# A change to a kernel

A Trainium2 kernel in raw Bass. Each change is traced through the code before it is run; then its result is given, and at the end why.

## The inputs

The reference program's inputs, by name, type and shape:

~~~text
L0_attn_a_x: float32 [8, 256, 128]
L0_attn_a_in_proj_w: float32 [512, 128]
L0_attn_a_in_proj_b: float32 [512]
L0_attn_a_conv_w: float32 [256, 1, 4]
L0_attn_a_conv_b: float32 [256]
L0_attn_a_x_proj_w: float32 [40, 256]
L0_attn_a_dt_proj_w: float32 [256, 8]
L0_attn_a_dt_proj_b: float32 [256]
L0_attn_a_A_log: float32 [256, 16]
L0_attn_a_D_param: float32 [256]
L0_attn_a_out_proj_w: float32 [128, 256]
L0_attn_a_out_proj_b: float32 [128]
L0_attn_b_W: float32 [384, 128]
L0_attn_b_b: float32 [384]
L0_ffn_w_qr: float32 [4, 128]
L0_ffn_w_kvr: float32 [4, 128]
L0_ffn_w_q: float32 [4, 512, 128]
L0_ffn_w_kv: float32 [4, 1024, 128]
L0_ffn_w_out: float32 [4, 128, 512]
L0_ffn_null_kv: float32 [2, 4, 8, 1, 64]
L0_ffn_null_token: float32 [1, 1, 128]
L1_attn_a_W_qk: float32 [128, 128]
L1_attn_a_W_v: float32 [128, 128]
L1_attn_a_alibi_slope: float32 [1]
L1_attn_b_w_attn: float32 [384, 128]
L1_attn_b_w_proj: float32 [128, 128]
L1_ffn_W_r: float32 [128, 128]
L1_ffn_W_k: float32 [128, 128]
L1_ffn_W_v: float32 [128, 128]
L1_ffn_mu_r: float32 [128]
L1_ffn_mu_k: float32 [128]
L2_attn_a_Wq: float32 [128, 128]
L2_attn_a_bq: float32 [128]
L2_attn_a_Wk: float32 [128, 128]
L2_attn_a_bk: float32 [128]
L2_attn_a_Wv: float32 [128, 128]
L2_attn_a_bv: float32 [128]
L2_attn_a_Wo: float32 [128, 128]
L2_attn_a_bo: float32 [128]
L2_attn_a_R: float32 [8, 8]
L2_attn_b_Wq: float32 [128, 128]
L2_attn_b_bq: float32 [128]
L2_attn_b_Wk: float32 [128, 128]
L2_attn_b_bk: float32 [128]
L2_ffn_router_w: float32 [128, 8]
L2_ffn_router_b: float32 [8]
L2_ffn_w1: float32 [8, 128, 512]
L2_ffn_b1: float32 [8, 512]
L2_ffn_w2: float32 [8, 512, 128]
L2_ffn_b2: float32 [8, 128]
L2_ffn_ow1: float32 [128, 512]
L2_ffn_ob1: float32 [512]
L2_ffn_ow2: float32 [512, 128]
L2_ffn_ob2: float32 [128]
L3_attn_a_Wq: float32 [1024, 128]
L3_attn_a_bq: float32 [1024]
L3_attn_a_Wk: float32 [1024, 128]
L3_attn_a_bk: float32 [1024]
L3_attn_a_Wv: float32 [1024, 128]
L3_attn_a_bv: float32 [1024]
L3_attn_a_Wo: float32 [128, 1024]
L3_attn_a_bo: float32 [128]
L3_attn_b_Wq: float32 [128, 128]
L3_attn_b_Wk: float32 [128, 128]
L3_attn_b_Wv: float32 [128, 128]
L3_attn_b_Wo: float32 [128, 128]
L3_ffn_in_proj_w: float32 [4, 384, 128]
L3_ffn_in_proj_b: float32 [4, 384]
L3_ffn_out_proj_w: float32 [4, 128, 128]
L3_ffn_out_proj_b: float32 [4, 128]
L3_ffn_ln1_w: float32 [4, 128]
L3_ffn_ln1_b: float32 [4, 128]
L3_ffn_lin1_w: float32 [4, 512, 128]
L3_ffn_lin1_b: float32 [4, 512]
L3_ffn_lin2_w: float32 [4, 128, 512]
L3_ffn_lin2_b: float32 [4, 128]
L3_ffn_ln2_w: float32 [4, 128]
L3_ffn_ln2_b: float32 [4, 128]
L3_ffn_gate_w: float32 [4, 128]
L3_ffn_gate_b: float32 [4]
~~~

## The kernel

This version passes the check below. Parts that the changes do not touch are left out, as marked.

~~~python
from contextlib import ExitStack
import concourse.bass as bass
import numpy as np
from concourse import mybir
F32 = mybir.dt.float32
BF16 = mybir.dt.bfloat16
ALU = mybir.AluOpType
ACT = mybir.ActivationFunctionType
AX_X = mybir.AxisListType.X
P = 128
B, T, D = 8, 256, 128
TT = T // P
NT = B * TT
# ... lines 14 to 20 left out
    def __init__(self, nc, name):
        self.nc, self.name, self.stack, self.sems = nc, name, ExitStack(), []
    def sb(self, name, shape, dt=F32):
        return self.stack.enter_context(self.nc.sbuf_tensor(f"{self.name}_{name}", shape, dt))
    def ps(self, name, shape, dt=F32):
        return self.stack.enter_context(self.nc.psum_tensor(f"{self.name}_{name}", shape, dt))
    def sem(self, name):
        s = self.nc.alloc_semaphore(f"{self.name}_{name}")
        self.sems.append(s)
        return s
# ... lines 31 to 37 left out
class Steps:
    def __init__(self, eng, sem):
        self.eng, self.sem, self.n = eng, sem, 0
    def mark(self, ins):
        self.n += 1
        ins.then_inc(self.sem, 1)
# ... lines 44 to 48 left out
    def restart(self):
# ... lines 50 to 56 stand in the diff
        veps = st.sb("veps", [P, NT])
        rstd = st.sb("rstd", [P, NT])
        hTp = st.ps("hTp", [P, 4, 512])
        stats_done, aggr_done, veps_done = st.sem("stats"), st.sem("aggr"), st.sem("veps")
        rstd_done, h_done, turned = st.sem("rstd"), st.sem("h"), st.sem("turned")
        loaded = st.sem("loaded")
        with nc.Block() as block:
            if big is not None:
                which, iota = big
                @block.sync
                def _(sp):
# ... lines 68 to 70 left out
                    sp.dma_start(g.BIG[:, half:width], g.a[which][:, half:width]).then_inc(loaded, 16)
# ... lines 72 to 87 stand in the diff
            def _(pool):
# ... lines 89 to 97 stand in the diff
                        .then_inc(rstd_done, 1)
# ... lines 99 to 105 stand in the diff
            def _(act):
# ... lines 107 to 110 left out
    def __init__(self):
        self.at, self.n, self.parts = {}, 0, []
# ... lines 113 to 125 left out
class SlotPlan:
    H, HD, HP, NC = 16, 8, 4, 4
# ... lines 128 to 130 left out
    def __init__(self, units, early, late, extra, mask=None, first=(), maxima=True):
        self.units, self.U, self.mask = units, units * self.NC, mask
        self.lag = 1 if mask is None else 2
        self.steps = range(-1, self.U + extra)
        self.tables = early, late
        self.keys, self.queries, self.masked = self.KEYS[mask], self.QUERIES[mask], self.MASKED.get(mask)
        self.n = [hi - lo for lo, hi in self.queries]
        self.width = sum(self.n)
        self.first = list(first) + [("qk", 0), ("v", 0)]
        order = self.first[:]
        for u in self.steps:
            order += self.early(u)
            if maxima and u + 1 < self.U:
                order.append(("m", u + 1))
            order += self.late(u)
        self.number = {item: n for n, item in enumerate(order)}
# ... lines 147 to 162 left out
        return self.pair(4 * u + 4, p)
# ... lines 164 to 169 stand in the diff
    def __init__(self, st):
        self.zeroed = st.sem("zeroed")
        self.v_zeroed = st.sem("v_zeroed")
        self.qk_first = [st.sem(f"qk_first{c}") for c in range(4)]
        self.cut = st.sem("cut")
        self.x_mm = st.sem("x_mm")
        self.x_used = st.sem("x_used")
        self.stored = st.sem("stored")
        self.qk_in = st.sem("qk_in")
        self.scored = st.sem("scored")
        self.maxed = st.sem("maxed")
        self.st_mm = st.sem("st_mm")
        self.expd = st.sem("expd")
        self.masked = st.sem("masked")
        self.pv = st.sem("pv")
        self.oc_cp = st.sem("oc_cp")
        self.turned = st.sem("turned")
        self.recip = st.sem("recip")
# ... lines 188 to 228 stand in the diff
class SlotBuffers:
    def __init__(self, st, a):
        self.qk = st.sb("qk", [P, 2, 2, a.NC, T])
        self.pk = st.sb("pk", [P, 2, 2, T])
        self.qA = st.sb("qA", [P, 2, T])
        self.v = st.sb("v", [P, 2, TT, a.H, 32])
        self.negm = st.sb("negm", [P, 2, TT, P])
        self.sT = st.sb("sT", [P, a.lag + 1, a.HP, TT * a.n[0]])
        self.oc = st.sb("oc", [P, 2, T])
        self.rden = st.sb("rden", [P, 2, TT, a.HP])
        self.o = st.sb("o", [P, 2, TT, D])
        self.oT = st.sb("oT", [P, T])
        self.R = st.ps("R", [P, 6, 512])
        self.X = st.ps("X", [P, 512])
        self.OB = st.ps("OB", [P, 512])
        self.sems = SlotSems(st)
def slot_setup_pool(pool, a, b):
    pool.memset(b.negm[:], 0.0).then_inc(b.sems.zeroed, 1)
    pool.memset(b.qk[:, 1, 0, :, :], 0.0).then_inc(b.sems.zeroed, 1)
# ... lines 248 to 314 left out
def slot_scores_pe(pe, g, a, b, u):
# ... lines 316 to 322 left out
    S = [b.R[:, a.scores_at(u, h // 2), :][:, h % 2, :] for h in range(a.HP)]
# ... lines 324 to 411 left out
        ins = pool.affine_select(out=m[:, :, 0:P], in_=m[:, :, 0:P], compare_op=ALU.is_ge, fill=0.0, base=0,
                                 pattern=[[0, 2 * TT], [1, P]], channel_multiplier=-1)
# ... lines 414 to 421 left out
def slot_max_dve(dve, a, b, u, p):
    s = b.sems
    dve.wait_ge(s.scored, 2 * u + p + 1)
    S = b.R[:, a.scores_at(u, p), :]
    at = slice(64 * p + a.HD, 64 * p + a.HD + 33, 32)
    if a.mask is None:
        ins = dve.tensor_reduce(b.negm[:, u % 2, :, at].rearrange("p t h -> p h t"),
                                S.rearrange("p h (t k) -> p h t k", t=TT), AX_X, ALU.max, negate=True)
# ... lines 430 to 440 left out
def slot_norm_dve(dve, a, b, j):
# ... lines 442 to 447 left out
    dve.tensor_tensor(b.o[:, r % 2, :, 32 * c:32 * (c + 1)].rearrange("p t (h e) -> p t h e", h=a.HP),
# ... lines 449 to 467 stand in the diff
        with nc.Block() as block:
            @block.sync
            def _(sp):
                for r in range(B):
# ... lines 472 to 491 stand in the diff
# ... lines 492 to 519 left out
            def _(act):
# ... lines 521 to 536 left out
                for u in a.steps:
# ... lines 538 to 544 left out
                    for item in a.late(u):
# ... lines 546 to 556 stand in the diff
# ... lines 557 to 568 left out
                    if 0 <= j < U:
                        r, c = divmod(j, NC)
                        if c == 0 and r >= 2:
                            if project:
                                dve.wait_ge(s.x_mm, a.number[("t", r - 2)] + 1)
# ... lines 574 to 583 stand in the diff
                 "high_copied", "high_masked", "pv", "oc_cp", "turned", "den", "recip", "o_norm")
        (self.zeroed, self.v_zeroed, self.x_mm, self.x_used, self.bent, self.phi, self.stored, self.qk_in, self.scored,
         self.low_masked, self.high_copied, self.high_masked, self.pv, self.oc_cp, self.turned, self.den, self.recip,
         self.o_norm) = [st.sem(n) for n in names]
        self.qk_first = [st.sem(f"qk_first{c}") for c in range(4)]
class LinearBuffers:
    def __init__(self, st, a):
        self.qk = st.sb("qk", [P, 2, 2, a.NC, T])
        self.pk = st.sb("pk", [P, 2, 2 * T])
        self.ex = st.sb("ex", [P, 2 * T])
        self.v = st.sb("v", [P, 2, TT, a.H, 32])
        self.sT = st.sb("sT", [P, a.lag + 1, a.HP, TT * a.n[0]])
        self.oc = st.sb("oc", [P, 2, T])
        self.rden = st.sb("rden", [P, 2, TT, a.HP])
        self.o = st.sb("o", [P, 2, TT, D])
        self.oT = st.sb("oT", [P, T])
        self.S = st.ps("S", [P, a.HP, 512])
        self.X = st.ps("X", [P, 512])
# ... lines 602 to 608 stand in the diff
    U, NC, HP = a.U, a.NC, a.HP
    scratch = nc.dram_tensor(f"{name}_scratch", (2, P, 2 * T), F32).ap()
# ... lines 611 to 617 stand in the diff
            return t[:, 2 * p:2 * p + 2, :].rearrange("p h (k q) -> p (h k) q", k=TT)[:, :, 0:P]
        with nc.Block() as block:
            @block.sync
            def _(sp):
                for r in range(B):
# ... lines 623 to 636 left out
                    if r >= 2:
                        sp.wait_ge(s.scored, 2 * NC * (r - 1))
                    of = scratch[r % 2].rearrange("(c h e) (n t) -> h e n c t", c=NC, h=HP, n=2)
                    for h in range(HP):
# ... lines 641 to 657 stand in the diff
# ... lines 658 to 759 left out
            def _(dve):
# ... lines 761 to 773 left out
                def norm(j):
# ... lines 775 to 783 left out
                    dve.tensor_tensor(b.o[:, r % 2, :, 32 * c:32 * (c + 1)].rearrange("p t (h e) -> p t h e", h=HP),
# ... lines 785 to 795 stand in the diff
                    for what, r in a.early(u):
                        if what == "y":
                            dve.wait_ge(s.x_mm, a.number[("y", r)] + 1)
                            xb = g.x[:, TT * r:TT * r + TT, :]
                            dve.tensor_tensor(xb, xb, b.X[:, 0:T].rearrange("p (t d) -> p t d", t=TT), ALU.add)\
                               .then_inc(s.x_used, 1)
                    if 0 <= u < U:
                        mask_low(u)
                    if 0 <= u - a.lag < U:
                        norm(u - a.lag)
# ... lines 806 to 816 stand in the diff
    a = SlotPlan(UNITS, early, late, 14)
    U, NC = a.U, a.NC
    scale = a.HD ** -0.5
    scratch = nc.dram_tensor(f"{name}_scratch", (2, P, 2 * T), F32).ap()
    with Stage(nc, name) as st:
# ... lines 822 to 829 left out
# ... lines 830 to 836 stand in the diff
# ... lines 837 to 845 left out
        stats = st.sb("stats", [P, 2, TT, 6])
        mv = st.sb("mv", [P, 2, TT, 2])
        veps = st.sb("veps", [P, 2, TT])
        rstd = st.sb("rstd", [P, 2, TT])
# ... lines 850 to 870 left out
        def at_step(u, c, rel):
            r = u // NC + rel
            return r if u % NC == c and 0 <= r < UNITS else None
        with nc.Block() as block:
            @block.sync
            def _(sp):
# ... lines 877 to 890 left out
                for r in range(UNITS):
# ... lines 892 to 896 left out
                    if r + 2 < UNITS:
                        sp.wait_ge(s.x_mm, max(a.number[("v", r)], a.number[("qk", r)]) + 1)
                        sp.wait_ge(s.x_used, a.number[("qk", r)] + 1)
# ... lines 900 to 909 stand in the diff
                    pool.wait_ge(veps_done, count)
                    pool.tensor_tensor(rstd[:, n, :], veps[:, n, :], g.neg_half[:, 0:TT], ALU.pow)\
                        .then_inc(rstd_ready, 1)
                moments = 0
                scaled = 0
                for u in a.steps:
# ... lines 916 to 935 left out
                    if (r := at_step(u, 1, -3)) is not None:
# ... lines 937 to 939 left out
# ... lines 940 to 945 stand in the diff
# ... lines 946 to 1006 left out
            def _(act):
# ... lines 1008 to 1038 left out
                for u in a.steps:
# ... lines 1040 to 1046 left out
                    for item in a.late(u):
# ... lines 1048 to 1060 stand in the diff
                    of = masked if k else lg
# ... lines 1062 to 1100 left out
                for u in a.steps:
# ... lines 1102 to 1143 left out
                    if (r := at_step(u, 1, -3)) is not None:
                        dve.wait_ge(rstd_ready, powers)
# ... lines 1146 to 1148 left out
                        ins.then_inc(r2_norm, 1)
                    if (r := at_step(u, 2, -3)) is not None:
                        dve.wait_ge(r2_scaled, 2 * r + 2)
# ... lines 1152 to 1158 stand in the diff
    scale = HD ** -0.5
    FRONT, TURN, PV, PROJ = 2, 2, 3, 4
# ... lines 1161 to 1166 left out
    number = {item: n for n, item in enumerate(item for u in steps for item in fronts(u) + projected(u))}
    with Stage(nc, name) as st:
# ... lines 1169 to 1178 left out
        S = st.ps("S", [P, 2, 2, 512])
        PT = st.ps("PT", [P, 2, 512])
        O = st.ps("O", [P, 512])
        X = st.ps("X", [P, 512])
# ... lines 1183 to 1188 stand in the diff
            def _(pool):
                pool.tensor_tensor(g.x[:], g.x[:], g.w("L3a_bo").unsqueeze(1).to_broadcast([P, NT, D]), ALU.add)\
                    .then_inc(bo_added, 1)
                for u in range(U):
                    pool.wait_ge(recip, u + 1)
# ... lines 1194 to 1199 stand in the diff
                    n = number[item]
                    if n:
                        pe.wait_ge(x_used, n)
                for u in steps:
                    if 0 <= u < U:
                        pe.wait_ge(x_used, number[("qk", u)] + 1)
# ... lines 1206 to 1289 left out
            def _(dve):
                dve.wait_ge(bias, 1)
                for u in steps:
# ... lines 1293 to 1311 left out
                    for item in projected(u):
# ... lines 1313 to 1315 left out
                        dve.wait_ge(x_mm, number[item] + 1)
# ... lines 1317 to 1322 stand in the diff
        d = st.sb("d", [P, 2, C])
# ... lines 1324 to 1330 left out
        (mu_ready, diff, mixed_k, mixed_r, k_mm, relu, squared, r_mm, v_mm, sig, multiplied, added) = [
            st.sem(n) for n in ("mu_ready", "diff", "mixed_k", "mixed_r", "k_mm", "relu", "squared", "r_mm",
                                "v_mm", "sig", "multiplied", "added")]
# ... lines 1334 to 1396 left out
def kernel_attention_stage(nc, g, name):
    C = 512
    H, HD = 16, 8
    inv = HD ** -0.5
    with Stage(nc, name) as st:
# ... lines 1402 to 1422 left out
        with nc.Block() as block:
# ... lines 1424 to 1524 left out
            def _(dve):
# ... lines 1526 to 1548 left out
                for j in range(8 + 2):
# ... lines 1550 to 1552 left out
                    if n >= 0:
                        dve.wait_ge(y_mm, n + 1)
                        xb = g.x[:, TT * n:TT * n + TT, :]
                        dve.tensor_tensor(xb, xb, Y[:, 0:T].rearrange("p (t n) -> p t n", t=TT), ALU.add)\
                           .then_inc(y_add, 1)
# ... lines 1558 to 1564 stand in the diff
# ... lines 1565 to 1569 left out
    with Stage(nc, name) as st:
# ... lines 1571 to 1581 left out
        bufT = st.sb("bufT", [P, NS])
# ... lines 1583 to 1586 left out
# ... lines 1587 to 1593 stand in the diff
            HT = sr.ps("HT", [P, 4, C])
            loaded, turned, hT_cp, steps_done, logits, onehot_ready, counted = [
                sr.sem(n) for n in ("loaded", "h_turned", "hT_cp", "steps", "logits", "onehot", "counted")]
            with nc.Block() as block:
                @block.sync
                def _(sp):
# ... lines 1600 to 1605 left out
                    sp.wait_ge(cleared, 1)
                    sp.dma_start(sent.rearrange("(k p) d -> p k d", p=P), bufT[:].rearrange("p (k d) -> p k d", d=D))\
                      .then_inc(sent_zero, 16)
                    if big is not None:
# ... lines 1610 to 1619 stand in the diff
# ... lines 1620 to 1638 left out
                        act.activation(g.hT[:, r * T:(r + 1) * T], HT[:, r % 4, 0:T], ACT.Copy).then_inc(hT_cp, 1)
# ... lines 1640 to 1651 stand in the diff
                                             g.w("moe_rb").unsqueeze(1).to_broadcast([P, NT, E]), ALU.add))
# ... lines 1653 to 1675 left out
        with Stage(nc, name + "e") as se:
            H = se.ps("H", [P, 2, C])
# ... lines 1678 to 1856 left out
def alibi_attention_stage(nc, g, name):
    scale = D ** -0.5
    with Stage(nc, name) as st:
# ... lines 1860 to 1869 left out
        S = st.ps("S", [P, 2, 512])
# ... lines 1871 to 2295 left out
class RoutedPlan:
    G, NB = 4, 4
    UNITS = 4 * B
    GROUPS = UNITS // NB
    TAIL = 5
    def __init__(self):
        self.steps = []
        for i in range(self.UNITS + self.TAIL):
            items = []
            if i == 0:
                items += self.front(0, "gather") + self.front(0, "q") + self.front(0, "k")
            if i < self.UNITS:
                items.append(("v", i))
                nxt = i // self.NB + 1
                if nxt < self.GROUPS and i % self.NB:
                    items += self.front(nxt, ("gather", "q", "k")[i % self.NB - 1])
            if 0 <= i - 1 < self.UNITS:
                items.append(("turn", i - 1))
            self.steps.append(items)
        self.number = {item: n for n, item in enumerate(item for s in self.steps for item in s)}
# ... lines 2316 to 2318 left out
    def unit(self, i):
# ... lines 2320 to 2326 stand in the diff
    wq, wk, wv, wo = g.big("r_wq"), g.big("r_wk"), g.big("r_wv"), g.big("r_wo")
    with Stage(nc, name) as st:
        sig = st.sb("sig", [P, TT, B, 2 * G])
        slot = st.sb("slot", [P, TT, B, 2 * G])
        rcount = st.sb("rcount", [P, TT, B])
# ... lines 2332 to 2338 stand in the diff
            best = sr.sb("best", [ROWS, 8])
            mask_kv = sr.sb("mask_kv", [ROWS, T])
            mask = sr.sb("mask", [ROWS, T])
# ... lines 2342 to 2353 left out
            with nc.Block() as block:
# ... lines 2355 to 2364 left out
                def _(pool):
# ... lines 2366 to 2372 stand in the diff
                    for r in range(B + 1):
# ... lines 2374 to 2409 left out
                    act.activation(nw[:].rearrange("h s d -> h (s d)"), NW[0:H, :], ACT.Copy)
# ... lines 2411 to 2422 stand in the diff
# ... lines 2423 to 2447 left out
        with Stage(nc, name + "a") as sa:
# ... lines 2449 to 2465 left out
            S = sa.ps("S", [P, 2, 512])
            PT = sa.ps("PT", [P, 512])
# ... lines 2468 to 2473 stand in the diff
# ... lines 2474 to 2477 left out
            with nc.Block() as block:
# ... lines 2479 to 2625 left out
                def _(pool):
                    def scale_onehots(group):
# ... lines 2628 to 2633 left out
                        for k in range(NB):
# ... lines 2635 to 2637 left out
                            if u >= 2 * NB:
                                pool.wait_ge(f_mm, plan.number[("turn", u - 2 * NB)] + 1)
                            pool.tensor_tensor(sq[:, u % (2 * NB), :, :], oh[:, k, :, 0:NQ],
                                               sig[:, :, b, s:s + 1].to_broadcast([P, TT, NQ]), ALU.mult)
                            pool.tensor_tensor(oh[:, k, :, NQ + NK:], oh[:, k, :, NQ:NQ + NK],
# ... lines 2643 to 2649 stand in the diff
# ... lines 2650 to 2659 left out
                def _(dve):
# ... lines 2661 to 2672 left out
                    for i in range(U + plan.TAIL):
# ... lines 2674 to 2703 left out
                        if 0 <= j < U:
# ... lines 2705 to 2707 left out
                            else:
                                dve.wait_ge(added, TT * (j - B + 1))
                            dve.wait_ge(scattered, j + 1)
                            for h in range(TT):
                                xt = g.x[:, TT * b + h, :]
# ... lines 2713 to 2718 stand in the diff
            return stack.enter_context(nc.sbuf_tensor("all_" + name, shape, dt))
        self.a = a
        self.at = weights.at
        self.x = sb("x", [P, NT, D])
        self.h = sb("h", [P, NT, D])
        self.hT = sb("hT", [P, NTOK + 2 * T])
        self.W = sb("W", [P, weights.n])
        self.first_columns = weights.first_columns
        self.w_rest = nc.alloc_semaphore("w_rest")
        self.enc_layout = weights.enc_layout
        self.big_at = {**weights.routed.at, **weights.moe.at}
        self.big_n = {"routed": weights.routed.n, "moe": weights.moe.n}
        self.ident = sb("ident", [P, P])
        self.ident_bf = sb("ident_bf", [P, P], BF16)
        self.ones = sb("ones", [P, P])
        self.neg_half = sb("neg_half", [P, NT])
        self.eps = sb("eps", [P, TT])
        self.causal01 = sb("causal01", [P, T])
        self.masks = {m: sb(f"mask_{m}", [P, TT, T], BF16) for m in ("causal", "window")}
    def w(self, name):
        c, n, rows = self.at[name]
        return self.W[0:rows, c:c + n]
# ... lines 2741 to 2800 left out
# ... lines 2801 to 2806 stand in the diff
# ... lines 2807 to 2809 left out
        big = ExitStack()
        for n in layers:
# ... lines 2812 to 2814 left out
            if n == min({9, 11} & set(layers), default=None):
                load = ("moe", P)
# ... lines 2817 to 2848 stand in the diff
                big.close()
# ... lines 2850 to 2868 left out
    W = Weights()
# ... lines 2870 to 2885 left out
    W.first_columns = W.n
# ... lines 2887 to 2974 left out
    W.enc_layout = (experts[0][0].at, experts[0][0].n, experts[0][1].at, experts[0][1].n)
    W.enc_a = np.stack([e[0].packed() for e in experts])
    W.enc_b = np.stack([e[1].packed() for e in experts])
# ... lines 2978 to 3011 left out
~~~

## The check

Each version is built for the chip and then run in the instruction-level simulator with its race detector on. The run must end, and the outputs must be finite and agree with the reference within bounds. A version can fail by a data race, a semaphore race, a deadlock, NaN or inf, wrong values, a read of memory that it has not written, or a refusal by the build. The simulator fills memory that was never written with NaN and refuses most reads of bytes that still belong to an earlier tile.

## Change 1, to the kernel above

~~~diff
--- before.py
+++ after.py
@@ -50,7 +50,9 @@
         self.wait()
         self.eng.sem_clear(self.sem)
         self.n = 0
-def layer_norm_stage(nc, g, name, big=None):
+def layer_norm_stage(nc, g, name, big=None, have=0):
+    first = TT * have
+    groups = [range(t, min(t + 4, NT)) for t in range(first, NT, 4)]
     with Stage(nc, name) as st:
         stats = st.sb("stats", [P, NT, 6])
         mv = st.sb("mean_var", [P, NT, 2])
@@ -72,16 +74,16 @@
                     sp.wait_ge(loaded, 32)
             @block.vector
             def _(dve):
-                for c in range(5):
-                    if c < 4:
-                        for t in range(4 * c, 4 * c + 4):
+                for c in range(len(groups) + 1):
+                    if c < len(groups):
+                        for t in groups[c]:
                             dve.bn_stats(stats[:, t, :], g.x[:, t, :]).then_inc(stats_done, 1)
-                        for t in range(4 * c, 4 * c + 4):
-                            dve.wait_ge(stats_done, t + 1)
+                        for t in groups[c]:
+                            dve.wait_ge(stats_done, t - first + 1)
                             dve.bn_aggr(mv[:, t, :], stats[:, t, :]).then_inc(aggr_done, 1)
                     if c >= 1:
                         dve.wait_ge(rstd_done, c)
-                        for t in range(4 * c - 4, 4 * c):
+                        for t in groups[c - 1]:
                             dve.tensor_scalar(g.h[:, t, :], g.x[:, t, :], mv[:, t, 0:1], rstd[:, t:t + 1],
                                               ALU.subtract, ALU.mult).then_inc(h_done, 1)
             @block.gpsimd
@@ -89,9 +91,9 @@
                 if big is not None:
                     pool.iota(g.iota_free[:], pattern=[[1, iota]], base=0, channel_multiplier=0,
                               allow_small_or_imprecise_dtypes=True)
-                for c in range(4):
-                    tiles = slice(4 * c, 4 * c + 4)
-                    pool.wait_ge(aggr_done, 4 * c + 4)
+                for c, group in enumerate(groups):
+                    tiles = slice(group[0], group[-1] + 1)
+                    pool.wait_ge(aggr_done, group[-1] - first + 1)
                     pool.tensor_scalar(veps[:, tiles], mv[:, tiles, 1], LN_EPS, None, ALU.add).then_inc(veps_done, 1)
                     pool.wait_ge(veps_done, c + 1)
                     pool.tensor_tensor(rstd[:, tiles], veps[:, tiles], g.neg_half[:, tiles], ALU.pow)\
@@ -99,7 +101,8 @@
             @block.tensor
             def _(pe):
                 for t in range(NT):
-                    pe.wait_ge(h_done, t + 1)
+                    if t >= first:
+                        pe.wait_ge(h_done, t - first + 1)
                     pe.transpose(hTp[:, t // 4, (t % 4) * P:(t % 4 + 1) * P], g.h[:, t, :],
                                  g.ident[:]).then_inc(turned, 1)
             @block.scalar
@@ -164,6 +167,9 @@
     def turns(self, u, c):
         r = u // self.NC + 2
         return r if 0 <= u < self.U and u % self.NC == c and r < self.units else None
+    def behind(self, u, c, rel):
+        r = u // self.NC - rel
+        return r if u % self.NC == c and 0 <= r < self.units else None
     def ends(self, j):
         return j // self.NC if 0 <= j < self.U and j % self.NC == self.NC - 1 else None
 class SlotSems:
@@ -188,41 +194,52 @@
         self.o_norm = st.sem("o_norm")
         self.o_taken = st.sem("o_taken")
 class BatchNorms:
-    def __init__(self, st, batches):
-        self.batches = batches
-        self.stats = st.sb("ln_stats", [P, 2, TT, 6])
-        self.mv = st.sb("ln_mv", [P, 2, TT, 2])
-        self.veps = st.sb("ln_veps", [P, 2, TT])
-        self.rstd = st.sb("ln_rstd", [P, 2, TT])
-        self.stats_done = st.sem("ln_stats_done")
-        self.var_ready = st.sem("ln_var_ready")
-        self.veps_done = st.sem("ln_veps_done")
-        self.rstd_ready = st.sem("ln_rstd_ready")
-        self.h_ready = st.sem("ln_h_ready")
+    def __init__(self, st, first=0, name="ln"):
+        self.first = first
+        self.stats = st.sb(f"{name}_stats", [P, 2, TT, 6])
+        self.mv = st.sb(f"{name}_mv", [P, 2, TT, 2])
+        self.veps = st.sb(f"{name}_veps", [P, 2, TT])
+        self.rstd = st.sb(f"{name}_rstd", [P, 2, TT])
+        self.stats_done = st.sem(f"{name}_stats_done")
+        self.var_ready = st.sem(f"{name}_var_ready")
+        self.veps_done = st.sem(f"{name}_veps_done")
+        self.rstd_ready = st.sem(f"{name}_rstd_ready")
+        self.h_ready = st.sem(f"{name}_h_ready")
     def moments_dve(self, dve, g, r):
-        if r >= 2:
-            dve.wait_ge(self.h_ready, r - 1)
+        n = r - self.first
+        if n >= 2:
+            dve.wait_ge(self.h_ready, n - 1)
         for t in range(TT):
-            dve.bn_stats(self.stats[:, r % 2, t, :], g.x[:, TT * r + t, :]).then_inc(self.stats_done, 1)
+            dve.bn_stats(self.stats[:, n % 2, t, :], g.x[:, TT * r + t, :]).then_inc(self.stats_done, 1)
         for t in range(TT):
-            dve.wait_ge(self.stats_done, TT * r + t + 1)
-            ins = dve.bn_aggr(self.mv[:, r % 2, t, :], self.stats[:, r % 2, t, :])
+            dve.wait_ge(self.stats_done, TT * n + t + 1)
+            ins = dve.bn_aggr(self.mv[:, n % 2, t, :], self.stats[:, n % 2, t, :])
         ins.then_inc(self.var_ready, 1)
     def power_pool(self, pool, g, r):
-        pool.wait_ge(self.var_ready, r + 1)
-        pool.tensor_tensor(self.veps[:, r % 2, :], self.mv[:, r % 2, :, 1], g.eps[:, 0:TT], ALU.add)\
+        n = r - self.first
+        pool.wait_ge(self.var_ready, n + 1)
+        pool.tensor_tensor(self.veps[:, n % 2, :], self.mv[:, n % 2, :, 1], g.eps[:, 0:TT], ALU.add)\
             .then_inc(self.veps_done, 1)
-        pool.wait_ge(self.veps_done, r + 1)
-        pool.tensor_tensor(self.rstd[:, r % 2, :], self.veps[:, r % 2, :], g.neg_half[:, 0:TT], ALU.pow)\
+        pool.wait_ge(self.veps_done, n + 1)
+        pool.tensor_tensor(self.rstd[:, n % 2, :], self.veps[:, n % 2, :], g.neg_half[:, 0:TT], ALU.pow)\
             .then_inc(self.rstd_ready, 1)
     def apply_dve(self, dve, g, r):
-        dve.wait_ge(self.rstd_ready, r + 1)
+        n = r - self.first
+        dve.wait_ge(self.rstd_ready, n + 1)
         for t in range(TT):
-            ins = dve.tensor_scalar(g.h[:, TT * r + t, :], g.x[:, TT * r + t, :], self.mv[:, r % 2, t, 0:1],
-                                    self.rstd[:, r % 2, t:t + 1], ALU.subtract, ALU.mult)
+            ins = dve.tensor_scalar(g.h[:, TT * r + t, :], g.x[:, TT * r + t, :], self.mv[:, n % 2, t, 0:1],
+                                    self.rstd[:, n % 2, t:t + 1], ALU.subtract, ALU.mult)
         ins.then_inc(self.h_ready, 1)
+    def rest_dve(self, dve, g):
+        for r in range(self.first, min(self.first + 2, B)):
+            self.moments_dve(dve, g, r)
+        for r in range(self.first, B):
+            self.apply_dve(dve, g, r)
+            if r + 2 < B:
+                self.moments_dve(dve, g, r + 2)
     def turn_pe(self, pe, g, r, to):
-        pe.wait_ge(self.h_ready, r + 1)
+        if r >= self.first:
+            pe.wait_ge(self.h_ready, r - self.first + 1)
         for t in range(TT):
             last = pe.transpose(to[:, t * P:(t + 1) * P], g.h[:, TT * r + t, :], g.ident[:])
         return last
@@ -449,19 +466,22 @@
                       tk[:, :, :, 0:a.HD],
                       b.rden[:, j % 2, :, :].unsqueeze(3).to_broadcast([P, TT, a.HP, a.HD]), ALU.mult)\
        .then_inc(s.o_norm, 1)
-def slot_attention_stage(nc, g, name, W, scale, mask=None, project=False):
+def slot_attention_stage(nc, g, name, W, scale, mask=None, project=False, have=0, leave=0):
     early, late = {0: [("qk", 1)], 1: [("v", 1)]}, {3: [("h", 2)]}
     if project:
         early[3], late[2] = [("y", -1)], [("t", -1)]
     a = SlotPlan(B, early, late, 4, mask, [("h", 0), ("h", 1)])
     U, NC = a.U, a.NC
+    MOMENTS, POWER, APPLY = ((0, 2), (0, 2), (2, 2)) if project else ((2, 1), (3, 1), (0, 2))
     scratch = nc.dram_tensor(f"{name}_scratch", (2, P, 2 * T), F32).ap()
     with Stage(nc, name) as st:
         b = SlotBuffers(st, a)
         s = b.sems
-        ln = BatchNorms(st, B)
+        ln = BatchNorms(st, have)
+        nx = BatchNorms(st, 0, "next")
         bqs = st.sb("bqs", [P, 1])
         bias = st.sem("bias")
+        x_done = st.sem("x_done")
         wq, wk, wv = (g.w(W + n) for n in ("wq", "wk", "wv"))
         has_bias = g.has(W + "bq")
         hT = [g.hT[:, r * T:(r + 1) * T] for r in range(B)]
@@ -472,20 +492,23 @@
                     slot_store_sp(sp, a, b, scratch, r)
             @block.gpsimd
             def _(pool):
-                ln.power_pool(pool, g, 0)
-                ln.power_pool(pool, g, 1)
+                for r in range(have, 2):
+                    ln.power_pool(pool, g, r)
                 slot_setup_pool(pool, a, b)
-                for u in range(U + a.lag):
+                for u in range(U + 2):
                     if u < U and mask is not None:
                         slot_cut_pool(pool, a, b, u)
-                    if (r := a.turns(u, 1)) is not None:
+                    if (r := a.turns(u, 1)) is not None and r >= have:
                         ln.power_pool(pool, g, r)
                     if not project and (r := a.ends(u - a.lag)) is not None:
                         xb = g.x[:, TT * r:TT * r + TT, :]
                         pool.wait_ge(s.o_norm, u - a.lag + 1)
                         pool.tensor_tensor(xb, xb, b.o[:, r % 2, :, :], ALU.add).then_inc(s.o_taken, 1)
                         pool.wait_ge(s.o_taken, r + 1)
-                        pool.tensor_tensor(xb, xb, g.w(W + "bv").unsqueeze(1).to_broadcast([P, TT, D]), ALU.add)
+                        pool.tensor_tensor(xb, xb, g.w(W + "bv").unsqueeze(1).to_broadcast([P, TT, D]), ALU.add)\
+                            .then_inc(x_done, 1)
+                    if (r := a.behind(u, *POWER)) is not None and r < leave:
+                        nx.power_pool(pool, g, r)
             @block.tensor
             def _(pe):
                 def other(item):
@@ -546,11 +569,11 @@
                         other(item)
             @block.vector
             def _(dve):
-                ln.moments_dve(dve, g, 0)
-                ln.moments_dve(dve, g, 1)
+                for r in range(have, 2):
+                    ln.moments_dve(dve, g, r)
                 slot_setup_q_dve(dve, a, b)
-                ln.apply_dve(dve, g, 0)
-                ln.apply_dve(dve, g, 1)
+                for r in range(have, 2):
+                    ln.apply_dve(dve, g, r)
                 slot_setup_v_dve(dve, a, b)
                 for u in a.steps:
                     if u + 1 < U:
@@ -574,10 +597,18 @@
                             else:
                                 dve.wait_ge(s.o_taken, r - 1)
                         slot_norm_dve(dve, a, b, j)
-                    if (r := a.turns(u, 1)) is not None:
+                    if (r := a.turns(u, 1)) is not None and r >= have:
                         ln.moments_dve(dve, g, r)
-                    if (r := a.turns(u, 2)) is not None:
+                    if (r := a.turns(u, 2)) is not None and r >= have:
                         ln.apply_dve(dve, g, r)
+                    if (r := a.behind(u, *MOMENTS)) is not None and r < leave:
+                        if project:
+                            dve.wait_ge(s.x_used, a.number[("y", r)] + 1)
+                        else:
+                            dve.wait_ge(x_done, r + 1)
+                        nx.moments_dve(dve, g, r)
+                    if (r := a.behind(u, *APPLY)) is not None and r < leave:
+                        nx.apply_dve(dve, g, r)
 class LinearSems:
     def __init__(self, st):
         names = ("zeroed", "v_zeroed", "x_mm", "x_used", "bent", "phi", "stored", "qk_in", "scored", "low_masked",
@@ -602,7 +633,7 @@
         self.O = st.ps("O", [P, 512])
         self.TK = st.ps("TK", [P, 512])
         self.sems = LinearSems(st)
-def linear_attention_stage(nc, g, name):
+def linear_attention_stage(nc, g, name, have=0, leave=0):
     early = {2: [("t", -1)], 3: [("y", -1)]}
     late = {0: [("qk", 1)], 1: [("v", 1)], 3: [("h", 2)]}
     a = SlotPlan(B, early, late, 5, "causal", [("h", 0), ("h", 1)], maxima=False)
@@ -611,7 +642,8 @@
     with Stage(nc, name) as st:
         b = LinearBuffers(st, a)
         s = b.sems
-        ln = BatchNorms(st, B)
+        ln = BatchNorms(st, have)
+        nx = BatchNorms(st, 0, "next")
         wq, wk, wv, wo = (g.w("L1b_" + n) for n in ("wq", "wk", "wv", "wo"))
         hT = [g.hT[:, r * T:(r + 1) * T] for r in range(B)]
         def diagonal(t, p):
@@ -641,17 +673,20 @@
                         sp.dma_start(b.qk[32 * h:32 * h + a.HD, r % 2, :, :, :], of[h]).then_inc(s.qk_in, 16)
             @block.gpsimd
             def _(pool):
-                ln.power_pool(pool, g, 0)
-                ln.power_pool(pool, g, 1)
+                for r in range(have, 2):
+                    ln.power_pool(pool, g, r)
                 pool.memset(b.qk[:, 1, :, :, :], 0.0).then_inc(s.zeroed, 1)
-                for u in range(U):
-                    pool.wait_ge(s.high_copied, u + 1)
-                    m = diagonal(b.sT[:, u % (a.lag + 1), :, :], 1)
-                    pool.affine_select(out=m, in_=m, compare_op=ALU.is_ge, fill=0.0, base=0,
-                                       pattern=[[0, 2 * TT], [1, P]], channel_multiplier=-1)\
-                        .then_inc(s.high_masked, 1)
-                    if (r := a.turns(u, 1)) is not None:
+                for u in range(U + 1):
+                    if u < U:
+                        pool.wait_ge(s.high_copied, u + 1)
+                        m = diagonal(b.sT[:, u % (a.lag + 1), :, :], 1)
+                        pool.affine_select(out=m, in_=m, compare_op=ALU.is_ge, fill=0.0, base=0,
+                                           pattern=[[0, 2 * TT], [1, P]], channel_multiplier=-1)\
+                            .then_inc(s.high_masked, 1)
+                    if (r := a.turns(u, 1)) is not None and r >= have:
                         ln.power_pool(pool, g, r)
+                    if (r := a.behind(u, 0, 2)) is not None and r < leave:
+                        nx.power_pool(pool, g, r)
             @block.tensor
             def _(pe):
                 def other(item):
@@ -785,11 +820,11 @@
                                       tk[:, :, :, 0:a.HD],
                                       b.rden[:, j % 2, :, :].unsqueeze(3).to_broadcast([P, TT, HP, a.HD]), ALU.mult)\
                        .then_inc(s.o_norm, 1)
-                ln.moments_dve(dve, g, 0)
-                ln.moments_dve(dve, g, 1)
+                for r in range(have, 2):
+                    ln.moments_dve(dve, g, r)
                 dve.memset(b.qk[:, 0, :, :, :], 0.0).then_inc(s.zeroed, 1)
-                ln.apply_dve(dve, g, 0)
-                ln.apply_dve(dve, g, 1)
+                for r in range(have, 2):
+                    ln.apply_dve(dve, g, r)
                 slot_setup_v_dve(dve, a, b)
                 phi(0)
                 for u in a.steps:
@@ -806,11 +841,16 @@
                     for what, r in a.late(u):
                         if what == "qk":
                             phi(r)
-                    if (r := a.turns(u, 1)) is not None:
+                    if (r := a.turns(u, 1)) is not None and r >= have:
                         ln.moments_dve(dve, g, r)
-                    if (r := a.turns(u, 2)) is not None:
+                    if (r := a.turns(u, 2)) is not None and r >= have:
                         ln.apply_dve(dve, g, r)
-def encoder_stage(nc, g, name):
+                    if (r := a.behind(u, 0, 2)) is not None and r < leave:
+                        dve.wait_ge(s.x_used, a.number[("y", r)] + 1)
+                        nx.moments_dve(dve, g, r)
+                    if (r := a.behind(u, 2, 2)) is not None and r < leave:
+                        nx.apply_dve(dve, g, r)
+def encoder_stage(nc, g, name, have=0, leave=0):
     E, UNITS, NF = 4, 2 * B, 4
     early = {0: [("qk", 1)], 1: [("f1", -2)], 2: [("y", -1)], 3: [("f3", -2)]}
     late = {0: [("t1", -2)], 1: [("t", -1)], 2: [("f2", -2)], 3: [("v", 1)]}
@@ -830,7 +870,8 @@
         pick_rows = st.sb("pick_rows", [B, B, 2])
         gate_rows = st.sb("gate_rows", [B, B, 2])
         lg, ex, gate, masked, cand = (z[:, n, :] for n in range(5))
-        ln = BatchNorms(st, B)
+        ln = BatchNorms(st, have)
+        nx = BatchNorms(st, 0, "next")
         (summed, logits, chain, expd, pick_rows_done, picks_mm, numbers, gate_rows_done, gates_mm, lg_done) = [
             st.sem(n) for n in ("summed", "logits", "chain", "gate_expd", "pick_rows_done", "picks_mm", "numbers",
                                 "gate_rows_done", "gates_mm", "lg_done")]
@@ -900,10 +941,11 @@
                         load(r + 2, "a")
             @block.gpsimd
             def _(pool):
-                for r in range(B):
+                for r in range(have, min(have + 2, B)):
                     ln.power_pool(pool, g, r)
-                    if r == 1:
-                        slot_setup_pool(pool, a, b)
+                slot_setup_pool(pool, a, b)
+                for r in range(have + 2, B):
+                    ln.power_pool(pool, g, r)
                 def power(n, count):
                     pool.wait_ge(var_ready, count)
                     pool.tensor_tensor(veps[:, n, :], mv[:, n, :, 1], g.eps[:, 0:TT], ALU.add).then_inc(veps_done, 1)
@@ -940,6 +982,8 @@
                         pool.tensor_tensor(r2[:], r2[:], rows_of(r, "n2b"), ALU.add).then_inc(r2_scaled, 1)
                         pool.wait_ge(r2_scaled, 2 * r + 2)
                         pool.sem_inc(weights_free, 1)
+                    if (r := at_step(u, 0, -4)) is not None and r % 2 and r // 2 < leave:
+                        nx.power_pool(pool, g, r // 2)
             @block.tensor
             def _(pe):
                 def other(item):
@@ -1048,13 +1092,8 @@
                         other(item)
             @block.vector
             def _(dve):
-                ln.moments_dve(dve, g, 0)
-                ln.moments_dve(dve, g, 1)
+                ln.rest_dve(dve, g)
                 slot_setup_q_dve(dve, a, b)
-                for r in range(B):
-                    ln.apply_dve(dve, g, r)
-                    if r + 2 < B:
-                        ln.moments_dve(dve, g, r + 2)
                 d = Steps(dve, chain)
                 iota = g.w("enc_iota")
                 def pick(k):
@@ -1152,7 +1191,12 @@
                         xb = tokens(g.x, r)
                         dve.scalar_tensor_tensor(out=xb, in0=r2[:], scalar=gates[:, r:r + 1], in1=xb, op0=ALU.mult,
                                                  op1=ALU.add).then_inc(unit_done, 1)
-def wide_attention_stage(nc, g, name):
+                    if (r := at_step(u, 3, -3)) is not None and r % 2 and r // 2 < leave:
+                        dve.wait_ge(unit_done, r + 1)
+                        nx.moments_dve(dve, g, r // 2)
+                    if (r := at_step(u, 1, -4)) is not None and r % 2 and r // 2 < leave:
+                        nx.apply_dve(dve, g, r // 2)
+def wide_attention_stage(nc, g, name, leave=0):
     H, HD = 16, 64
     NC = H * HD // P
     U = B * NC
@@ -1183,6 +1227,8 @@
         (bias, bo_added, x_mm, x_used, scored, maxed, expd, recip, normed, turned, prT_cp, pv, oT_cp) = [
             st.sem(n) for n in ("bias", "bo_added", "x_mm", "x_used", "scored", "maxed", "expd", "recip", "normed",
                                 "turned", "prT_cp", "pv", "oT_cp")]
+        nx = BatchNorms(st, 0, "next")
+        left = {NC * (r + 1) + PROJ: r for r in range(leave)}
         wq, wk, wv, wo, bq, bk, bv = (g.w("L3a_" + n) for n in ("wq", "wk", "wv", "wo", "bq", "bk", "bv"))
         with nc.Block() as block:
             @block.gpsimd
@@ -1194,6 +1240,8 @@
                     p = pr[:, u % 3, :, :, :].rearrange("p h t k -> p (h t) k")
                     pool.tensor_tensor(p, p, rinv[:, u % 3, :, :].rearrange("p h t -> p (h t)").unsqueeze(2)
                                        .to_broadcast([P, 2 * TT, T]), ALU.mult).then_inc(normed, 1)
+                    if u in left:
+                        nx.power_pool(pool, g, left[u])
             @block.tensor
             def _(pe):
                 def use_bank(item):
@@ -1317,6 +1365,12 @@
                         xb = g.x[:, TT * b:TT * b + TT, :]
                         dve.tensor_tensor(xb, xb, X[:, 0:T].rearrange("p (t d) -> p t d", t=TT), ALU.add)\
                            .then_inc(x_used, 1)
+                    if u in left:
+                        r = left[u]
+                        dve.wait_ge(x_used, number[("y", NC * r + NC - 1)] + 1)
+                        nx.moments_dve(dve, g, r)
+                    if u - 2 in left:
+                        nx.apply_dve(dve, g, left[u - 2])
 def channel_mix_stage(nc, g, name):
     C = 512
     with Stage(nc, name) as st:
@@ -1558,7 +1612,7 @@
                         dve.wait_ge(y_add, n + 1)
                         dve.tensor_tensor(xb, xb, g.w("L2a_bo").unsqueeze(1).to_broadcast([P, TT, D]), ALU.add)
 MOE_E, MOE_CAP, MOE_H = 8, 160, 512
-def moe_stage(nc, g, name, big=None):
+def moe_stage(nc, g, name, big=None, have=0):
     E, CAP, C = MOE_E, MOE_CAP, 512
     NS = E * CAP
     NBLK = NS // P
@@ -1587,7 +1641,7 @@
         yT = st.sb("yT", [P, NS])
         cleared, back_zero, sent_zero = [st.sem(n) for n in ("cleared", "back_zero", "sent_zero")]
         with Stage(nc, name + "r") as sr:
-            ln = BatchNorms(sr, B)
+            ln = BatchNorms(sr, have)
             L = sr.ps("L", [P, C])
             CU = sr.ps("CU", [P, C])
             TO = sr.ps("TO", [P, C])
@@ -1610,10 +1664,11 @@
                         sp.wait_ge(loaded, 32)
                 @block.gpsimd
                 def _(pool):
-                    for r in range(B):
+                    for r in range(have, min(have + 2, B)):
                         ln.power_pool(pool, g, r)
-                        if r == 1:
-                            pool.memset(bufT[:], 0.0).then_inc(cleared, 1)
+                    pool.memset(bufT[:], 0.0).then_inc(cleared, 1)
+                    for r in range(have + 2, B):
+                        ln.power_pool(pool, g, r)
                     pool.memset(back[:], 0.0).then_inc(back_zero, 1)
                 @block.tensor
                 def _(pe):
@@ -1640,12 +1695,7 @@
                 @block.vector
                 def _(dve):
                     d = Steps(dve, steps_done)
-                    ln.moments_dve(dve, g, 0)
-                    ln.moments_dve(dve, g, 1)
-                    for r in range(B):
-                        ln.apply_dve(dve, g, r)
-                        if r + 2 < B:
-                            ln.moments_dve(dve, g, r + 2)
+                    ln.rest_dve(dve, g)
                     iota = g.w("moe_iota").unsqueeze(1).to_broadcast([P, NT, E])
                     dve.wait_ge(logits, 1)
                     d.done(dve.tensor_tensor(lg[:], L[:, 0:NT * E].rearrange("p (t e) -> p t e", t=NT),
@@ -2320,7 +2370,7 @@
         group, k = divmod(i, self.NB)
         g_, half = divmod(group, 2)
         return g_, half * self.NB + k
-def routed_attention_stage(nc, g, name, big=None):
+def routed_attention_stage(nc, g, name, big=None, have=0, leave=0):
     plan = RoutedPlan()
     U, NB, G, H, DH, NQ, NK = plan.UNITS, plan.NB, plan.G, 8, 64, 128, 64
     ROWS = B * 2 * G
@@ -2332,7 +2382,7 @@
         missed = st.sb("missed", [P, TT, B])
         nw = st.sb("nw", [H, 4, D])
         with Stage(nc, name + "r") as sr:
-            ln = BatchNorms(sr, B)
+            ln = BatchNorms(sr, have)
             lg = sr.sb("lg", [P, TT, B, 2 * G])
             row = sr.sb("row", [ROWS, T])
             work = sr.sb("work", [ROWS, T])
@@ -2366,7 +2416,7 @@
                     if big is not None:
                         pool.iota(g.iota_free[:], pattern=[[1, iota]], base=0, channel_multiplier=0,
                                   allow_small_or_imprecise_dtypes=True)
-                    for r in range(B):
+                    for r in range(have, B):
                         ln.power_pool(pool, g, r)
                 @block.tensor
                 def _(pe):
@@ -2411,12 +2461,7 @@
                 @block.vector
                 def _(dve):
                     d = Steps(dve, steps)
-                    ln.moments_dve(dve, g, 0)
-                    ln.moments_dve(dve, g, 1)
-                    for r in range(B):
-                        ln.apply_dve(dve, g, r)
-                        if r + 2 < B:
-                            ln.moments_dve(dve, g, r + 2)
+                    ln.rest_dve(dve, g)
                     dve.wait_ge(logits, 1)
                     dve.tensor_copy(lg[:], L[:, 0:NT * 2 * G].rearrange("p (b h j) -> p h b j", b=B, h=TT))\
                        .then_inc(lg_ready, 1)
@@ -2468,6 +2513,8 @@
             OT = sa.ps("OT", [P, 512])
             OUT = sa.ps("OUT", [P, 512])
             X = sa.ps("X", [P, 512])
+            nx = BatchNorms(sa, 0, "next")
+            left = {U - B + 5 + r: r for r in range(leave)}
             (onehots, scaled, nullk, f_mm, f_cp, scored, maxed, shifted, expd, summed, recip, normed, turned,
              prT_cp, pv, oT_cp, projected, o_cp, scattered, added, nulled) = [
                 sa.sem(n) for n in ("onehots", "scaled", "nullk", "f_mm", "f_cp", "scored", "maxed", "shifted",
@@ -2643,7 +2690,11 @@
                                                sig[:, :, b, G + s:G + s + 1].to_broadcast([P, TT, NK]),
                                                ALU.mult).then_inc(scaled, 1)
                     scale_onehots(0)
-                    for i in range(U):
+                    for i in range(U + plan.TAIL):
+                        if i in left:
+                            nx.power_pool(pool, g, left[i])
+                        if i >= U:
+                            continue
                         if i % NB == 0 and i // NB + 1 < plan.GROUPS:
                             scale_onehots(i // NB + 1)
                         pool.wait_ge(recip, i + 1)
@@ -2713,6 +2764,12 @@
                                 dve.scalar_tensor_tensor(out=xt, in0=X[:, h * D:(h + 1) * D],
                                                          scalar=rcount[:, h, b:b + 1], in1=xt,
                                                          op0=ALU.mult, op1=ALU.add).then_inc(added, 1)
+                        if i in left:
+                            r = left[i]
+                            dve.wait_ge(added, TT * (U - B + r + 1))
+                            nx.moments_dve(dve, g, r)
+                        if i - 2 in left:
+                            nx.apply_dve(dve, g, left[i - 2])
 class Globals:
     def __init__(self, nc, stack, weights, a):
         def sb(name, shape, dt=F32):
@@ -2801,6 +2858,7 @@
 LAYERS = ["L0_attn_a", "L0_ffn", "L0_attn_b", "L0_ffn", "L1_attn_a", "L1_ffn", "L1_attn_b", "L1_ffn",
           "L2_attn_a", "L2_ffn", "L2_attn_b", "L2_ffn", "L3_attn_a", "L3_ffn", "L3_attn_b", "L3_ffn"]
 OWN_NORM = ("L1_attn_b", "L0_ffn", "L2_ffn", "L0_attn_b", "L2_attn_b", "L3_attn_b", "L3_ffn")
+LEFT = {"L0_ffn": 6, "L0_attn_b": 7, "L1_attn_b": 7, "L2_attn_b": 7, "L3_attn_a": 7, "L3_ffn": 7, "L3_attn_b": 7}
 def build_program(nc, weights, a, layers=range(16)):
     with ExitStack() as stack:
         g = Globals(nc, stack, weights, a)
@@ -2817,32 +2875,35 @@
             if load is not None:
                 place_big(nc, g, *load, n, big)
             name = LAYERS[n]
+            have = LEFT.get(LAYERS[n - 1], 0) if n and n - 1 in layers else 0
+            leave = LEFT.get(name, 0)
             if name not in OWN_NORM:
-                layer_norm_stage(nc, g, f"ln{n}", load)
+                layer_norm_stage(nc, g, f"ln{n}", load, have)
             if name == "L0_attn_a":
                 mamba_stage(nc, g, f"s{n}")
             elif name == "L0_ffn":
-                routed_attention_stage(nc, g, f"s{n}", load)
+                routed_attention_stage(nc, g, f"s{n}", load, have, leave)
             elif name == "L0_attn_b":
-                slot_attention_stage(nc, g, f"s{n}", "L0b_", 8 ** -0.5, mask="causal")
+                slot_attention_stage(nc, g, f"s{n}", "L0b_", 8 ** -0.5, mask="causal", have=have, leave=leave)
             elif name == "L2_attn_b":
-                slot_attention_stage(nc, g, f"s{n}", "L2b_", 128 ** -0.5)
+                slot_attention_stage(nc, g, f"s{n}", "L2b_", 128 ** -0.5, have=have, leave=leave)
             elif name == "L1_attn_b":
-                linear_attention_stage(nc, g, f"s{n}")
+                linear_attention_stage(nc, g, f"s{n}", have, leave)
             elif name == "L1_attn_a":
                 alibi_attention_stage(nc, g, f"s{n}")
             elif name == "L3_attn_a":
-                wide_attention_stage(nc, g, f"s{n}")
+                wide_attention_stage(nc, g, f"s{n}", leave)
             elif name == "L1_ffn":
                 channel_mix_stage(nc, g, f"s{n}")
             elif name == "L2_attn_a":
                 kernel_attention_stage(nc, g, f"s{n}")
             elif name == "L2_ffn":
-                moe_stage(nc, g, f"s{n}", load)
+                moe_stage(nc, g, f"s{n}", load, have)
             elif name == "L3_ffn":
-                encoder_stage(nc, g, f"s{n}")
+                encoder_stage(nc, g, f"s{n}", have, leave if n + 1 in layers else 0)
             elif name == "L3_attn_b":
-                slot_attention_stage(nc, g, f"s{n}", "L3b_", 8 ** -0.5, mask="window", project=True)
+                slot_attention_stage(nc, g, f"s{n}", "L3b_", 8 ** -0.5, mask="window", project=True, have=have,
+                                     leave=leave)
             if n == 0:
                 wait_stage(nc, g)
             if n in (3, 11):
~~~

### Trace

1. The hunks in order.
 - `layer_norm_stage`: `have`, `first`, `groups`; rebased `stats_done`, `aggr_done`, `h_done`.
 - `SlotPlan.behind`: pure arithmetic.
 - `BatchNorms`: slots and counts by `n = r - first`, a name prefix, `rest_dve`, and a conditional wait in `turn_pe`.
 - Slot stage: `nx`, `x_done`, pool loop to `U + 2`, guards `r >= have`.
 - Linear stage: `nx`, pool loop to `U + 1`.
 - Encoder: setup order, `nx` at steps 3/-3, 0/-4, 1/-4.
 - Wide: `nx`, `left`.
 - MoE: `rest_dve`, and `bufT` memset between two power loops.
 - Routed: `rest_dve`, pool loop to `U + plan.TAIL`, `left`.
 - `build_program`: `LEFT`, `have`, `leave`.

2. `layer_norm_stage`. With have=6, first=12 and groups=[12..15]. DVE: 4 bn_stats, waits `stats_done` 1..4, 4 bn_aggr. Pool waits `aggr_done` 15-12+1=4, powers `rstd[:,12:16]`, `rstd_done` 1. DVE c=1 waits 1 and writes h 12..15. PE waits `h_done` 1..4 only for t>=12. With have=7: first=14, one group [14,15], `aggr_done` 2. With have=0 the old numbers return. Tiles below first need h from the preceding stage, which step 11 takes up.

3. `BatchNorms` with first=7, B=8. `rest_dve`: moments 7 (n=0, slot 0, `stats_done` 1,2, `var_ready` 1), apply 7 (`rstd_ready` 1, `h_ready` 1). `turn_pe` for r=7 waits `h_ready` 1. First=6 in the slot stage: r=6,7 give n=0,1. First=0: n=2 waits `h_ready` 1, so slot 0 of mv and rstd is free. A pool loop over `range(have, B)` gives exactly the powers needed. These counts agree. Any direct wait on `ln.h_ready` in left-out encoder lines is not visible.

4. Slot stage, no project (MOMENTS (2,1), POWER (3,1), APPLY (0,2)). Batch r: moments at u=4r+6, power at 4r+7, apply at 4r+8. For r=0: 6, 7, 8; r=3: 18, 19, 20; r=6: 30, 31, 32. Pool now runs to u=33, DVE to 35, so all fit. Is x final at moments? Pool finishes x at `ends(u - a.lag)`: u=4r+5 for lag 2, 4r+4 for lag 1. The bias add now has `.then_inc(x_done, 1)` and DVE has `dve.wait_ge(x_done, r + 1)`. The final write is covered.

5. Could those waits form a cycle? DVE at step 4r+6 has already issued the maxima for u+1=4r+7 before it waits for `x_done`. Pool at 4r+5 needs `o_norm` 4r+4 from unit 4r+3. Pool's cut at 4r+7 comes before its power and rests on scores whose maximum DVE issued already. DVE needs `rstd_ready` only at 4r+8. Every printed dependence points backwards.

6. Slot stage, project (moments and power at 4r+8, apply at 4r+10). ("y", r) is placed at early step 3 with offset -1, so u=4r+7. DVE waits `x_used` for that item's number plus 1. Last: r=6 gives 32 and 34; pool reaches 33, DVE 35. For u=-1, `u % 4` is 3, which matches no project triple; in the other form it matches only POWER (3,1), with r=-2, rejected by `0 <= r`.

7. Does the early write of `g.h` hit a reader? The PE turn of ("h", r) comes about one batch before batch r's units in the plan. DVE passes `scored` waits for later PE work before apply r at 4r+8. The Trainium skill's tensor engine page says matmuls complete in program order, so that later count covers the transposes. `b.o`, `hT` and `qk` are other memory. The same argument holds for the linear stage, whose DVE passes `x_mm` of ("y", r).

8. Linear: moments 4r+8, power 4r+8, apply 4r+10; r=6 gives 32, 32, 34. Pool's new last trip is u=32 with the mask work under `if u < U`. DVE steps reach 36. The visible x add for y is at 4r+7 and moments wait for its `x_used` count.

9. Encoder: U=64, steps to 77. Odd unit r: `unit_done` at 4r+14, moments 4r+15, power 4r+16, apply 4r+17. r=1: 19, 20, 21; r=7: 43, 44, 45; r=13: 67, 68, 69. `dve.wait_ge(unit_done, r + 1)` orders the second unit's write of x. Batch r//2 = 0..6 increases one at a time, so n is contiguous. Readers of that batch's h feed units finished by then. Setup: pool powers two batches (or one with have=7), then zeroes; DVE runs `rest_dve` and then zeroes q. Neither waits for the other's zeroing in the printed lines, so the reorder does not block.

10. Wide and routed. Wide: NC=8, PROJ=4, left = 8r+12, i.e. 12..60; applies 14..62 in U=64. DVE waits for the last y, and pool powers after issuing `normed` for u, so unit u is not held behind it. Key ("y", 8r+7) is made in left-out code. Routed: left = 29..34, applies 31..36, both ranges end at 36. Unit 24+r is batch r's last, and `added` >= 2*(25+r) proves both halves. Suspicion: at i=29 pool waits for DVE's end of step 29 before normalising unit 29. A cycle would arise if unit 24's add depended on unit 29. The plan's last gather front is at i=25 for group 7, and "turn" runs one step behind. The printed five-step tail leaves room for an add four behind, but the exact PE order is left out; nothing printed closes the cycle. The gather at 25 also precedes the first h write at 31.

11. Pairing. n=2 takes 6, n=3 takes 7, n=4 takes 6, n=7 takes 7, n=11 takes 7, n=13 takes 7, n=14 takes 7, n=15 takes 7; all others take 0. Each consumer accepts `have`. Leaves are written for r < leave, exactly the batches skipped next. The encoder at 15 leaves nothing. Between the pairs the printed lines write neither x nor h.

12. Operands and space. `nx` repeats bn_stats, bn_aggr and pool add and pow on SBUF; no pool operand is in PSUM. It adds 96+32+16+16=160 bytes per partition and five semaphores, plus `x_done`. Prefix "next" avoids a name clash with "ln". MoE's `bufT` memset still increments `cleared` once.

13. Weighing: no printed count or range fails. The riskiest new access is DVE's read of `g.x` for the next norm, closed by `dve.wait_ge(x_done, r + 1)` and its counterparts on `x_used`, `unit_done` and `added`. The remaining doubt is a hidden wait or the routed pool order. The forecast is a pass.

Verdict before the run: it passes the check (chance of passing: 77 in 100).

### Result

The version deadlocked.

~~~text
DeadlockException: Deadlock detected!
simulate(): machine quiescent with 32 timeline(s) still parked — deadlock:
  core 0 I-4929: parked on SemWait { wait: SyncWait { sync_type: semaphore, id: 117, ant_name: Some("s1a_normed"), wait_mode: sem_ge_imm, wait_value: Some(64), wait_reg: None }, receive_overhead_ns: 29 }
  core 0 I-5468: parked on SemWait { wait: SyncWait { sync_type: semaphore, id: 109, ant_name: Some("s1a_f_mm"), wait_mode: sem_ge_imm, wait_value: Some(128), wait_reg: None }, receive_overhead_ns: 8 }
[cut]
~~~

## Trying a fix

In `s1a` one queue waits for `s1a_normed` at 64 and another for `s1a_f_mm` at 128; the other parked queues are cut. The routed DVE queue blocks itself. `left` is `{29: 0, 30: 1, 31: 2, ...}`. At i=31 it first calls `nx.moments_dve(dve, g, 2)`, whose n=2 waits for `h_ready` 1. Only `nx.apply_dve` of batch 0 raises it, and the added `if i - 2 in left:` stands below in that same step. Pool at i=31 then waits for `var_ready` 3 before normalising unit 31. PE likely needs that for `normed` 64, and the last turn likely supplies `f_mm` 128. The repair must apply batch r-2 before batch r's moments. Swapping the blocks keeps the slot guard. Elsewhere batches lie 4 or 8 steps apart, with apply at most 2 steps after moments.

~~~diff
--- before.py
+++ after.py
@@ -2765,10 +2765,10 @@
                                                          scalar=rcount[:, h, b:b + 1], in1=xt,
                                                          op0=ALU.mult, op1=ALU.add).then_inc(added, 1)
+                        if i - 2 in left:
+                            nx.apply_dve(dve, g, left[i - 2])
                         if i in left:
                             r = left[i]
                             dve.wait_ge(added, TT * (U - B + r + 1))
                             nx.moments_dve(dve, g, r)
-                        if i - 2 in left:
-                            nx.apply_dve(dve, g, left[i - 2])
 class Globals:
     def __init__(self, nc, stack, weights, a):
~~~

At i=31 the apply of batch 0 needs only `rstd_ready` 1, from Pool's i=29, and raises `h_ready` to 1 before the moments of batch 2 wait for it. Steps 32 to 34 repeat this, and 35 and 36 only apply. No count or buffer size changes. The risk is a fault that the deadlock hid, in this tail or in a later stage: a race on `g.h` or a left-out wait with an old count. A pass is the likelier outcome. Chance of passing: 80 in 100.

The patched version passed the check.

The run confirms that the two Vector blocks in the wrong order made the deadlock, and that the later stages pass the check with it mended; the patched version was not run on a chip. The patch cures the fault and gives up no part of the change. Pool still waits for the moments at i=29, 30 and 31 before it normalises those units. That the parked waits belong to the last unit and the last turn stays a guess at left-out lines.

## Why change 1 failed

The deciding rule is in the code: on one queue, a wait that stands ahead of its sole increment never returns. The Trainium skill calls the Vector queue strict FIFO, so a chip would hang too. Before the change the routed stage called `ln.apply_dve` for r ahead of `ln.moments_dve` for r + 2, which `rest_dve` keeps; the added blocks for `nx` had the reverse order.

The trace in hindsight. Step 10 went wrong. It listed "applies 31..36, both ranges end at 36", which checks ranges but not the order inside trip 31, where moments of batch 2 and apply of batch 0 meet. Its suspicion looked for a loop through Pool and unit 29 and ended with "nothing printed closes the cycle", but the blocking wait lies inside the Vector queue. Step 3 had already noted "n=2 waits `h_ready` 1, so slot 0 of mv and rstd is free", and took the increment as earlier without placing it for each stage. Joining the keys 29 and 31, the line `if i - 2 in left:` after `if i in left:`, and that wait would have shown the self-wait before the run. In the wide stage and the encoder batches are 8 trips apart, and in the slot and linear stages 4, so each apply comes before the next batch's moments there; only the routed stage has a spacing of one. Step 13 rested on counts and ranges, which say nothing of the order within a trip.

To carry over. When a double-buffered helper is placed at pipeline offsets, compare twice the batch spacing, the distance after which a slot comes round again, with the offset between its parts. On one queue the part that frees the slot must be issued before the part that waits for it: where the two distances are equal both parts fall in one trip and their order within it decides, and where the offset is the larger no order within a trip helps.
